# A change to a kernel

A Trainium2 kernel in raw Bass. Each change is traced through the code before it is run; then its result is given, and at the end why.

## The inputs

From the reference program:

~~~python
kernel_name = 'mk_lm_tower_d2_tok_ids256_r4_93718d'
~~~

The reference program's inputs, by name, type and shape:

~~~text
x: int32 [32, 512]
L0_tok_freq_bands: float32 [32]
L0_tok_w1: float32 [64, 128]
L0_tok_b1: float32 [128]
L0_tok_gamma: float32 [128]
L0_tok_beta: float32 [128]
L0_tok_w2: float32 [128, 64]
L0_tok_b2: float32 [64]
L0_attn_w_qkv: float32 [64, 192]
L0_attn_b_qkv: float32 [192]
L0_attn_w_proj: float32 [64, 64]
L0_attn_b_proj: float32 [64]
L0_ffn_router_w: float32 [8, 64]
L0_ffn_w1: float32 [8, 64, 64]
L0_ffn_b1: float32 [8, 64]
L0_ffn_w2: float32 [8, 64, 64]
L0_ffn_b2: float32 [8, 64]
L1_attn_Wqkv: float32 [64, 192]
L1_attn_bqkv: float32 [192]
L1_ffn_Wr: float32 [64, 8]
L1_ffn_br: float32 [8]
L1_ffn_W1: float32 [8, 64, 64]
L1_ffn_b1: float32 [8, 64]
L1_ffn_g1: float32 [8, 64]
L1_ffn_be1: float32 [8, 64]
L1_ffn_m1: float32 [8, 64]
L1_ffn_v1: float32 [8, 64]
L1_ffn_W2: float32 [8, 64, 64]
L1_ffn_b2: float32 [8, 64]
L1_ffn_g2: float32 [8, 64]
L1_ffn_be2: float32 [8, 64]
L1_ffn_m2: float32 [8, 64]
L1_ffn_v2: float32 [8, 64]
L1_ffn_Wo: float32 [8, 64, 64]
L1_ffn_bo: float32 [8, 64]
~~~

## The kernel

This version passes the check below. Parts that the changes do not touch are left out, as marked.

~~~python
from contextlib import ExitStack
import numpy as np
import concourse.bass as bass
from concourse import mybir
F32 = mybir.dt.float32
F32R = mybir.dt.float32r
BF16 = mybir.dt.bfloat16
I32 = mybir.dt.int32
ALU = mybir.AluOpType
ACT = mybir.ActivationFunctionType
AX = mybir.AxisListType.X
NB, T, D = 32, 512, 64
NP = NB // 2
HID = 2 * D
NF = D // 2
NE = 8
EP = NE // 2
NH, DH = 8, 8
KW, DIL = 31, 2
TG = T // DIL
QT = 32
NT = TG // QT
WIN = 64
# ... lines 24 to 27 left out
def window_start(t):
    return min(max(t * QT - KW // 2, 0), TG - WIN)
# ... lines 30 to 38 left out
def constants():
# ... lines 40 to 55 left out
    for half in range(2):
        for r in range(128):
            p = half * 128 + r
            first = min(max(p - KW // 2, 0), TG - KW) - window_start(p // QT)
# ... lines 60 to 69 left out
        for part in range(2):
# ... lines 71 to 76 left out
def allocate(nc, ctx):
    s = Buffers()
    def sb(name, shape, dt=F32):
        return ctx.enter_context(nc.sbuf_tensor(name, shape, dt))
    s.const = sb("const", [128, CONST_COLS])
# ... lines 82 to 91 left out
    s.a0_w = sb("a0_w", [128, 3, 128])
# ... lines 93 to 122 left out
def const(s, name, rows=128):
    at, n = CONST_AT[name]
    return s.const[0:rows, at:at + n]
def col(s, name, k=0):
    return s.cols[:, COLS[name] + k:COLS[name] + k + 1]
# ... lines 128 to 131 left out
def prepare(nc, s, a):
    with ExitStack() as ctx:
        def sb(name, shape, dt=F32):
            return ctx.enter_context(nc.sbuf_tensor(name, shape, dt))
        def sem(name):
            return ctx.enter_context(nc.semaphore(name))
# ... lines 138 to 158 left out
        ps = [ctx.enter_context(nc.psum_tensor(f"prep_ps{n}", [128, 512], F32)) for n in range(6)]
# ... lines 160 to 166 left out
        half = [lo, up]
# ... lines 168 to 215 left out
        def _(sp):
            sp.dma_start(x_in[:], a["x"]).then_inc(x_loaded, 16)
            sp.dma_start(s.const[:], a["const"]).then_inc(const_loaded, 16)
# ... lines 219 to 232 left out
        def _(te):
            te.wait_ge(const_loaded, 16)
            te.wait_ge(dve, 1)
            for c in range(4):
                nc.tensor.transpose(ps[0][:, c * NB:(c + 1) * NB], signal[:, c * 128:(c + 1) * 128],
                                    const(s, "ident", NB)[:, 0:NB]).then_inc(pe, 1)
# ... lines 239 to 244 left out
            nc.tensor.transpose(ps[2][:, 0:NB], sincos[:].rearrange("p a b -> p (a b)"),
                                const(s, "ident", NB)[:, 0:NB]).then_inc(pe, 1)
            nc.tensor.transpose(ps[3][0:NF, 0:NB], mag[:], const(s, "ident", NB)[:, 0:NB]).then_inc(pe, 1)
            te.wait_ge(dve, 21)
            nc.tensor.matmul(ps[4][:, 0:NB], w1m[:], mag_t[:], start=True, stop=True).then_inc(pe, 1)
            te.wait_ge(loaded, 16 * len(loads))
            nc.tensor.matmul(ps[5][:, 0:1], s.a0_wp[:], col(s, "a0_bv"), start=True, stop=True).then_inc(pe, 1)
        @block.vector
        def _(ve):
            n = [0]
            def step(ins):
                ins.then_inc(dve, 1)
# ... lines 257 to 298 left out
            wm = const(s, "winmask").rearrange("p (a w) -> p a w", a=2)
            for hf in range(2):
                step(v.tensor_copy(s.winmask[:, hf, :, :], wm[:, hf, :].unsqueeze(1).broadcast_to([128, NH, WIN])))
            step(v.tensor_copy(s.ident_b[:], const(s, "ident")))
            ve.wait_ge(pe, 12)
            step(v.tensor_tensor(col(s, "a0_bp"), ps[5][:, 0:1], col(s, "a0_bp"), ALU.add))
            def split(high, low, whole):
                step(v.tensor_copy(high, whole))
                step(v.tensor_tensor(low, whole, high.bitcast(F32), ALU.subtract))
# ... lines 308 to 313 left out
            step(v.tensor_scalar(bn[:, 0, :], cols4(s, "f1_v1"), BN_EPS, None, ALU.add))
            step(v.tensor_scalar(bn[:, 1, :], cols4(s, "f1_v2"), BN_EPS, None, ALU.add))
            step(v.tensor_scalar(v2row[:], v2row[:], BN_EPS, None, ALU.add))
# ... lines 317 to 320 left out
            for k in range(2):
                m = f"{k + 1}"
                step(v.tensor_tensor(cols4(s, "f1_g" + m), cols4(s, "f1_g" + m), bn[:, k, :], ALU.mult))
                step(v.tensor_tensor(bn[:, 2 + k, :], cols4(s, "f1_b" + m), cols4(s, "f1_m" + m), ALU.subtract))
                step(v.tensor_tensor(bn[:, 2 + k, :], bn[:, 2 + k, :], cols4(s, "f1_g" + m), ALU.mult))
                step(v.tensor_tensor(cols4(s, "f1_be" + m), cols4(s, "f1_be" + m), bn[:, 2 + k, :], ALU.add))
            step(v.tensor_tensor(g2row[:], g2row[:], v2row[:], ALU.mult))
            step(v.tensor_tensor(s.f1_w2[:].rearrange("p a b -> p (a b)"), s.f1_w2[:].rearrange("p a b -> p (a b)"), g2row[:], ALU.mult))
            for ep in range(EP):
                for c in range(2):
                    step(v.scalar_tensor_tensor(out=s.f1_wdup[:, ep, c, :], in0=s.f1_wo[:, ep, :], scalar=s.cols[:, COLS["f1_be2"] + ep:COLS["f1_be2"] + ep + 1],
                                                in1=bo[:, ep, :], op0=ALU.mult, op1=ALU.add))
            step(v.tensor_scalar(cols4(s, "f1_be2"), cols4(s, "f1_be2"), -1.0, None, ALU.mult))
# ... lines 334 to 337 left out
CREDITS = 16
def done(n):
    return n + (1 + CREDITS)
def give_credits(eng, *semaphores):
    for sem in semaphores:
        eng.sem_inc(sem, CREDITS)
def row(t, n):
    return t[:, bass.ds(n, 1), :].rearrange("p a b -> p (a b)")
class Step:
    def __init__(self, turn, offset, unroll):
        self.turn, self.offset, self.unroll = turn, offset, unroll
        self.n = turn * unroll + offset
        self.k = offset % unroll
    def of(self, size):
        return self.turn * (self.unroll // size) + self.offset // size
def staggered(eng, count, unroll, *stages):
    most = max(lead for lead, _ in stages)
    for n in range(-most, 0):
        for lead, stage in stages:
            if n + lead >= 0:
                stage(Step(0, n + lead, unroll))
    turns = count // unroll - 1
    with eng.Fori(0, turns) as turn:
        for k in range(unroll):
            for lead, stage in stages:
                stage(Step(turn, k + lead, unroll))
    for k in range(unroll):
        for lead, stage in stages:
            if k + lead < unroll:
                stage(Step(turns, k + lead, unroll))
def pool_copy(nc, s, out, in_):
    ones = s.one[:] if len(in_.shape) == 2 else s.one[:].unsqueeze(2)
    return nc.gpsimd.tensor_tensor(out, in_, ones.broadcast_to(in_.shape), ALU.mult)
def spectral_norm(nc, s):
    with ExitStack() as ctx:
        def sb(name, shape, dt=F32):
            return [ctx.enter_context(nc.sbuf_tensor(f"sn_{name}{k}", shape, dt)) for k in range(4)]
        def ps(name):
            return [ctx.enter_context(nc.psum_tensor(f"sn_{name}{k}", [128, T], F32)) for k in range(4)]
        def sem(name):
            return ctx.enter_context(nc.semaphore("sn_" + name))
        wh, wl = sb("wh", [128, HID], F32R), sb("wl", [128, HID], F32R)
        sq, ln, rstd = sb("sq", [128, T]), sb("ln", [128, T]), sb("rstd", [128, T])
        hid, var = ps("hid"), ps("var")
# ... lines 382 to 384 left out
        def _(pool):
            give_credits(pool, s_wh)
            def weights(at):
# ... lines 388 to 391 left out
                nc.gpsimd.tensor_tensor(wh[k][:], s.w1s[:], phase.broadcast_to([128, HID]), ALU.mult).then_inc(s_wh, 1)
            staggered(nc.gpsimd, NB, 4, (0, weights))
        @block.tensor
        def _(te):
            give_credits(te, s_hid, s_var)
# ... lines 397 to 402 left out
            def variance(at):
                n, k = at.n, at.k
                te.wait_ge(s_sq, done(n))
                te.wait_ge(s_ln, done(n - 4))
                nc.tensor.matmul(var[k][:], const(s, "mean128"), sq[k][:], start=True, stop=True).then_inc(s_var, 1)
            staggered(nc.tensor, NB, 4, (1, variance), (3, hidden))
        @block.scalar
        def _(sc):
            sc.preload_act_table_set("natural_log_exp_and_others")
            give_credits(sc, s_sq, s_ln, s_rstd)
            def squares(at):
                n, k = at.n, at.k
                sc.wait_ge(s_hid, done(n))
                sc.wait_ge(s_var, done(n - 4))
                nc.scalar.activation(sq[k][:], hid[k][:], ACT.Square, bias=s.tok_bias[:, bass.ds(n, 1)]).then_inc(s_sq, 1)
            def logarithm(at):
                n, k = at.n, at.k
                sc.wait_ge(s_var, done(n))
                sc.wait_ge(s_rstd, done(n - 4))
                nc.scalar.activation(ln[k][:], var[k][:], ACT.Ln, bias=s.eps[:]).then_inc(s_ln, 1)
            def root(at):
                n, k = at.n, at.k
                sc.wait_ge(s_ln, done(n))
                sc.wait_ge(s_z, done(n - 4))
                nc.scalar.activation(rstd[k][:], ln[k][:], ACT.Exp, scale=-0.5).then_inc(s_rstd, 1)
            staggered(nc.scalar, NB, 4, (2, squares), (1, logarithm), (0, root))
        @block.vector
        def _(ve):
            give_credits(ve, s_z, s_wl)
            def low(at):
                n, k = at.n, at.k
                ve.wait_ge(s_wh, done(n))
                ve.wait_ge(s_hid, done(n - 4))
                nc.vector.scalar_tensor_tensor(out=wl[k][:], in0=s.w1s[:], scalar=s.phase[:, bass.ds(n, 1)], in1=wh[k][:].bitcast(F32),
                                               op0=ALU.mult, op1=ALU.subtract).then_inc(s_wl, 1)
            def normalise(at):
                n, k = at.n, at.k
# ... lines 440 to 446 stand in the diff
        y = [ctx.enter_context(nc.psum_tensor(f"to_y{k}", [128, T], F32)) for k in range(4)]
        s_g, s_y, s_h = [ctx.enter_context(nc.semaphore("to_" + x)) for x in ("g", "y", "h")]
        block = ctx.enter_context(nc.Block())
        @block.scalar
        def _(sc):
            give_credits(sc, s_g)
            def gelu(at):
                sc.wait_ge(s_y, done(at.n - 4))
                nc.scalar.activation(g[at.k][:], s.z[:, bass.ds(at.n * 2, 2), :], ACT.Gelu, scale=col(s, "gamma"),
                                     bias=col(s, "beta")).then_inc(s_g, 1)
            staggered(nc.scalar, NP, 4, (0, gelu))
        @block.tensor
        def _(te):
            give_credits(te, s_y)
            def product(at):
                te.wait_ge(s_g, done(at.n))
                te.wait_ge(s_h, done(at.n - 4))
                nc.tensor.matmul(y[at.k][0:64, :], s.tok_w2[:], g[at.k][:, 0, :], start=True, stop=True)
                nc.tensor.matmul(y[at.k][64:128, :], s.tok_w2[:], g[at.k][:, 1, :], start=True, stop=True).then_inc(s_y, 1)
            staggered(nc.tensor, NP, 4, (0, product))
        @block.vector
        def _(ve):
            give_credits(ve, s_h)
            def bias(at):
                ve.wait_ge(s_y, done(at.n))
                nc.vector.tensor_scalar(row(s.h, at.n), y[at.k][:], col(s, "tok_b2"), None, ALU.add).then_inc(s_h, 1)
            staggered(nc.vector, NP, 4, (0, bias))
def layer_norm(nc, s, tag, features=False):
    with ExitStack() as ctx:
        def sb(name):
            return [ctx.enter_context(nc.sbuf_tensor(f"{tag}_{name}{k}", [128, T], F32)) for k in range(4)]
        sq, ln, rstd = sb("sq"), sb("ln"), sb("rstd")
        cen, var = [[ctx.enter_context(nc.psum_tensor(f"{tag}_{x}{k}", [128, T], F32)) for k in range(4)] for x in ("cen", "var")]
        s_cen, s_sq, s_var, s_ln, s_rstd, s_z, s_feat = [ctx.enter_context(nc.semaphore(f"{tag}_s_{x}"))
                                                         for x in ("cen", "sq", "var", "ln", "rstd", "z", "feat")]
        block = ctx.enter_context(nc.Block())
        @block.tensor
        def _(te):
            give_credits(te, s_cen, s_var)
            def centre(at):
                te.wait_ge(s_z, done(at.n - 4))
                nc.tensor.matmul(cen[at.k][:], const(s, "center"), row(s.h, at.n), start=True, stop=True).then_inc(s_cen, 1)
            def variance(at):
                te.wait_ge(s_sq, done(at.n))
                te.wait_ge(s_ln, done(at.n - 4))
                nc.tensor.matmul(var[at.k][:], const(s, "mean64"), sq[at.k][:], start=True, stop=True).then_inc(s_var, 1)
            staggered(nc.tensor, NP, 4, (1, variance), (3, centre))
        @block.scalar
        def _(sc):
            sc.preload_act_table_set("natural_log_exp_and_others")
            give_credits(sc, s_sq, s_ln, s_rstd)
# ... lines 498 to 501 left out
            def logarithm(at):
                sc.wait_ge(s_var, done(at.n))
                sc.wait_ge(s_rstd, done(at.n - 4))
                nc.scalar.activation(ln[at.k][:], var[at.k][:], ACT.Ln, bias=s.eps[:]).then_inc(s_ln, 1)
            def root(at):
                sc.wait_ge(s_ln, done(at.n))
                sc.wait_ge(s_z, done(at.n - 4))
                nc.scalar.activation(rstd[at.k][:], ln[at.k][:], ACT.Exp, scale=-0.5).then_inc(s_rstd, 1)
            staggered(nc.scalar, NP, 4, (2, squares), (1, logarithm), (0, root))
        @block.vector
        def _(ve):
            give_credits(ve, s_z)
            def normalise(at):
                ve.wait_ge(s_rstd, done(at.n))
                nc.vector.tensor_tensor(row(s.z, at.n), cen[at.k][:], rstd[at.k][:], ALU.mult).then_inc(s_z, 1)
            staggered(nc.vector, NP, 4, (0, normalise))
        @block.gpsimd
        def _(pool):
            if features:
                give_credits(pool, s_feat)
                def add(at):
                    pool.wait_ge(s_z, done(at.n))
                    pool.wait_ge(s_feat, done(at.n - 1))
                    nc.gpsimd.tensor_tensor(s.feat[:], s.feat[:], row(s.z, at.n), ALU.add).then_inc(s_feat, 1)
                staggered(nc.gpsimd, NP, 4, (0, add))
def neighbourhood_attention(nc, s):
    with ExitStack() as ctx:
        def sb(name, shape, dt=F32, n=2):
            return [ctx.enter_context(nc.sbuf_tensor(f"na_{name}{k}", shape, dt)) for k in range(n)]
        def ps(name, n=1):
            return [ctx.enter_context(nc.psum_tensor(f"na_{name}{k}", [128, 512], F32)) for k in range(n)]
        def sem(name):
            return ctx.enter_context(nc.semaphore("na_" + name))
        zt = sb("zt", [128, T])
        q = sb("q", [128, 2, 2, TG])
        kk = sb("k", [128, 2, TG])
        kblk = [s.z[:, NP + NH * k:NP + NH * k + NH, :].rearrange("p h (two t) -> p h two t", two=2) for k in range(2)]
        v = sb("v", [128, 2 * NT, 2, NH // 2, 18])
        diff, e = sb("diff", [128, NH * WIN]), sb("e", [128, NH * WIN])
        rowmax = sb("rowmax", [128, NH])
        et = sb("et", [128, NH // 2, 128])
# ... lines 543 to 557 stand in the diff
            for t in q:
                nc.gpsimd.memset(t[:], 0.0).then_inc(s_zero, 1)
            for t in v:
                nc.gpsimd.memset(t[:], 0.0).then_inc(s_zero, 1)
            pool.wait_ge(s_zero, 4)
            for t in v:
                nc.gpsimd.tensor_tensor(t[:, :, :, :, 16:18].rearrange("p a b c d -> p (a b c) d"),
                                        t[:, :, :, :, 16:18].rearrange("p a b c d -> p (a b c) d"),
                                        const(s, "vmask")[:, 16:18].unsqueeze(1).broadcast_to([128, 2 * NT * NH, 2]), ALU.add).then_inc(s_zero, 1)
            give_credits(pool, s_zt)
# ... lines 568 to 574 stand in the diff
        def _(te):
# ... lines 576 to 598 stand in the diff
                par, half, b = group(at)
                te.wait_ge(s_diff, done(at.n - 2))
                if at.k % 8 == 0:
                    te.wait_ge(s_k, done(at.of(8)))
                bank = p_s[at.k % 2]
                nc.tensor.matmul(bank[:, 0:NH * WIN], s.ident_b[:], s.winmask[:, half, :, :], start=True, stop=False, skip_group_check=True)
                for c in range(4):
                    t = 4 * half + c
                    w = window_start(t)
                    mm = nc.tensor.matmul(bank[QT * c:QT * c + QT, 0:NH * WIN], q[at.k // 8][:, b, par, t * QT:t * QT + QT],
                                          kblk[at.k // 8][:, :, par, w:w + WIN], start=False, stop=True, skip_group_check=True)
                mm.then_inc(s_score, 1)
            def transposes(at):
                te.wait_ge(s_e, done(at.n))
                te.wait_ge(s_etd, done(at.n - 2))
                for c in range(NH // 2):
                    mm = nc.tensor.transpose(p_t[at.k % 2][0:2 * WIN, c * 128:c * 128 + 128],
                                             e[at.k % 2][:, c * 2 * WIN:(c + 1) * 2 * WIN], const(s, "ident"))
                mm.then_inc(s_et, 1)
# ... lines 618 to 634 stand in the diff
                    te.wait_ge(s_otd, done(at.of(2)))
                    te.wait_ge(s_h, done(i - 1))
                    nc.tensor.matmul(p_out[:], s.a0_wp[:], ot[at.k // 8][:].rearrange("p a b -> p (a b)"), start=True, stop=True).then_inc(s_out, 1)
            staggered(nc.tensor, 8 * NP, 16, (9, scores), (6, transposes), (4, values), (2, turn), (0, project), (16, prepare_pair))
# ... lines 639 to 656 stand in the diff
                nc.scalar.activation(e[at.k % 2][:], diff[at.k % 2][:], ACT.Exp, scale=float(DH) ** -0.5).then_inc(s_e, 1)
            def fetch(at):
                sc.wait_ge(s_et, done(at.n))
                sc.wait_ge(s_o, done(at.n - 2))
                nc.scalar.activation(et[at.k % 2][0:2 * WIN, :, :].rearrange("p a b -> p (a b)"), p_t[at.k % 2][0:2 * WIN, :], ACT.Copy).then_inc(s_etd, 1)
            def fetch_output(at):
                if at.k % 2 == 1:
                    par, half, _ = group(at)
# ... lines 665 to 693 stand in the diff
                    if part == 5:
                        ins.then_inc(s_k, 1)
            def maximum(at):
                ve.wait_ge(s_score, done(at.n))
                sc_ = p_s[at.k % 2][:, 0:NH * WIN].rearrange("p (h w) -> p h w", h=NH)
                nc.vector.tensor_reduce(rowmax[at.k % 2][:], sc_, AX, ALU.max).then_inc(s_max, 1)
                ve.wait_ge(s_max, done(at.n))
                ve.wait_ge(s_e, done(at.n - 2))
                nc.vector.tensor_tensor(diff[at.k % 2][:].rearrange("p (h w) -> p h w", h=NH), sc_,
                                        rowmax[at.k % 2][:].unsqueeze(2).broadcast_to([128, NH, WIN]), ALU.subtract).then_inc(s_diff, 1)
# ... lines 704 to 710 stand in the diff
                nc.vector.tensor_tensor(on[at.k // 2 % 2][:, b, :].rearrange("p (c h d) -> p c h d", c=NH // 2, h=2),
                                        o[:, :, 0:16].rearrange("p c (h d) -> p c h d", h=2),
                                        rden[at.k % 2][:].unsqueeze(3).broadcast_to([128, NH // 2, 2, DH]), ALU.mult).then_inc(s_on, 1)
            def residual(at):
                if at.k % 8 == 7:
                    i = at.of(8)
                    ve.wait_ge(s_out, done(i))
# ... lines 718 to 724 stand in the diff
            return ctx.enter_context(nc.sbuf_tensor("ro_" + name, shape, dt))
        groups = NP * 4 * 2
        zt = [sb(f"zt{k}", [128, T]) for k in range(4)]
        logits, best, masked, picked, other = [sb(x, [128, groups, NE]) for x in ("logits", "best", "masked", "picked", "other")]
        first, second, top, total = [sb(x, [128, groups]) for x in ("first", "second", "top", "total")]
        p_l = [ctx.enter_context(nc.psum_tensor(f"ro_p{k}", [128, 4, 128], F32)) for k in range(4)]
        s_zt, s_l, s_ld, s_v, s_e = [ctx.enter_context(nc.semaphore("ro_" + x)) for x in ("s_zt", "s_l", "s_ld", "s_v", "s_e")]
        block = ctx.enter_context(nc.Block())
        def wide(t):
            return t[:].unsqueeze(2).broadcast_to([128, groups, NE])
        @block.gpsimd
        def _(pool):
            give_credits(pool, s_zt)
            def copy(at):
                pool.wait_ge(s_l, done(at.n - 4))
                pool_copy(nc, s, zt[at.k][:], row(s.z, at.n)).then_inc(s_zt, 1)
            staggered(nc.gpsimd, NP, 4, (0, copy))
        @block.tensor
        def _(te):
            give_credits(te, s_l)
            def product(at):
                te.wait_ge(s_zt, done(at.n))
                te.wait_ge(s_ld, done(at.n - 4))
                for c in range(4):
                    mm = nc.tensor.matmul(p_l[at.k][:, c, :], zt[at.k][:, c * 128:c * 128 + 128], s.moe_wr[:], start=True, stop=True)
                mm.then_inc(s_l, 1)
            staggered(nc.tensor, NP, 4, (0, product))
        @block.scalar
        def _(sc):
            sc.preload_act_table_set("natural_log_exp_and_others")
            sc.wait_ge(s_v, 11)
            nc.scalar.activation(masked[:], masked[:], ACT.Exp).then_inc(s_e, 1)
        @block.vector
        def _(ve):
            give_credits(ve, s_ld)
            all_logits = logits[:].rearrange("p (i g) e -> p i (g e)", i=NP)
            def fetch(at):
                ve.wait_ge(s_l, done(at.n))
                nc.vector.tensor_copy(row(all_logits, at.n).rearrange("p (c n) -> p c n", c=4), p_l[at.k][:, :, 0:2 * NE]).then_inc(s_ld, 1)
            staggered(nc.vector, NP, 4, (0, fetch))
            ve.wait_ge(s_ld, done(NP - 1))
            n = [0]
            def step(ins):
                ins.then_inc(s_v, 1)
# ... lines 769 to 771 left out
            rank = const(s, "rank").unsqueeze(1).broadcast_to([128, groups, NE])
            step(v.tensor_reduce(first[:], logits[:], AX, ALU.max))
            step(v.tensor_tensor(best[:], logits[:], wide(first), ALU.is_equal))
            step(v.tensor_tensor(best[:], best[:], rank, ALU.mult))
            step(v.tensor_reduce(top[:], best[:], AX, ALU.max))
            step(v.tensor_tensor(best[:], best[:], wide(top), ALU.is_equal))
            step(v.scalar_tensor_tensor(out=masked[:], in0=best[:], scalar=-3.0e38, in1=logits[:], op0=ALU.mult, op1=ALU.add))
            step(v.tensor_reduce(second[:], masked[:], AX, ALU.max))
            step(v.tensor_tensor(picked[:], masked[:], wide(second), ALU.is_equal))
            step(v.tensor_tensor(picked[:], picked[:], rank, ALU.mult))
            step(v.tensor_reduce(top[:], picked[:], AX, ALU.max))
            step(v.tensor_tensor(masked[:], logits[:], wide(first), ALU.subtract))
            step(v.tensor_tensor(picked[:], picked[:], wide(top), ALU.is_equal))
            step(v.tensor_tensor(picked[:], picked[:], best[:], ALU.add))
            ve.wait_ge(s_e, 1)
            step(v.tensor_tensor(other[:], picked[:], masked[:], ALU.mult))
            step(v.tensor_reduce(total[:], other[:], AX, ALU.add))
            step(v.reciprocal(total[:], total[:]))
            step(v.tensor_tensor(other[:], other[:], wide(total), ALU.mult))
# ... lines 791 to 793 left out
def stack_high(nc, s, zs, zrow):
    return pool_copy(nc, s, zs[:], zrow.unsqueeze(1).broadcast_to([128, 2, T]))
# ... lines 796 to 798 left out
def mixture_of_experts(nc, s):
    with ExitStack() as ctx:
        def sb(name, shape, dt=F32, n=2):
            return [ctx.enter_context(nc.sbuf_tensor(f"me_{name}{k}", shape, dt)) for k in range(n)]
        def ps(name, n=2):
            return [ctx.enter_context(nc.psum_tensor(f"me_{name}{k}", [128, T], F32)) for k in range(n)]
# ... lines 805 to 807 left out
        p_1, p_c, p_y, p_t = ps("p1"), ps("pc"), ps("py"), ps("pt", 1)[0]
        s_zero, s_ctin, s_high, s_low, s_hz, s_t, s_ct, s_w1, s_c, s_g, s_gw, s_w2, s_h = [
            ctx.enter_context(nc.semaphore("me_" + x)) for x in ("zero", "ctin", "high", "low", "hz", "t", "ct", "w1", "c", "g", "gw", "w2", "h")]
# ... lines 811 to 814 left out
        def _(pool):
            for t in ct:
                nc.gpsimd.memset(t[:].bitcast(F32), 0.0).then_inc(s_zero, 1)
            give_credits(pool, s_ctin, s_high, s_hz)
            def prepare(at):
                if at.k % 8 == 0:
                    i, k = at.of(8), at.k // 8
# ... lines 822 to 825 left out
                    nc.gpsimd.tensor_tensor(row(s.h, i), row(s.h, i), row(s.z, i), ALU.add).then_inc(s_hz, 1)
            staggered(nc.gpsimd, 8 * NP, 16, (0, prepare))
        @block.tensor
        def _(te):
            give_credits(te, s_t, s_w1, s_c, s_w2)
            te.wait_ge(s_zero, 2)
            def turn(at):
                if at.k % 8 == 0:
                    i = at.of(8)
                    te.wait_ge(s_ctin, done(i))
                    te.wait_ge(s_ct, done(i - 1))
                    for c in range(4):
                        mm = nc.tensor.transpose(p_t[0:4 * NE, c * 128:c * 128 + 128], ct_in[at.k // 8][:, c * 4 * NE:(c + 1) * 4 * NE], const(s, "ident"))
                    mm.then_inc(s_t, 1)
            def first(at):
                b, ep = where(at)
                if at.k % 8 == 0:
                    te.wait_ge(s_low, done(at.of(8)))
# ... lines 844 to 847 left out
            def spread(at):
                b, ep = where(at)
                if at.k % 8 == 0:
                    te.wait_ge(s_ct, done(at.of(8)))
                te.wait_ge(s_gw, done(at.n - 2))
                nc.tensor.matmul(p_c[at.k % 2][:], s.pick[:, b, ep, :], ct[at.k // 8][:], start=True, stop=True).then_inc(s_c, 1)
            def bias(at):
                if at.k % 8 == 0:
                    te.wait_ge(s_h, done(at.of(8) - 2))
# ... lines 857 to 864 left out
            staggered(nc.tensor, 8 * NP, 16, (4, first), (3, spread), (2, bias), (1, second), (10, turn))
        @block.scalar
        def _(sc):
            give_credits(sc, s_ct, s_g)
            def gelu(at):
# ... lines 870 to 872 left out
                nc.scalar.activation(g[at.k % 4][:], p_1[at.k % 2][:], ACT.Gelu, bias=col(s, "moe_b1", ep)).then_inc(s_g, 1)
            def fetch(at):
                if at.k % 8 == 0:
                    sc.wait_ge(s_t, done(at.of(8)))
                    sc.wait_ge(s_c, done(at.n - 9))
                    sc.wait_ge(s_w2, done(at.n - 9))
                    nc.scalar.activation(ct[at.k // 8][0:4 * NE, :], p_t[0:4 * NE, :], ACT.Copy).then_inc(s_ct, 1)
# ... lines 880 to 882 left out
        def _(ve):
            give_credits(ve, s_low, s_gw, s_h)
            def low(at):
# ... lines 886 to 890 left out
            def weigh(at):
# ... lines 892 to 894 left out
                nc.vector.tensor_tensor(gw[at.k % 4][:], p_c[at.k % 2][:], g[at.k % 4][:], ALU.mult).then_inc(s_gw, 1)
            def residual(at):
                if at.k % 8 == 7:
# ... lines 898 to 900 left out
                    nc.vector.tensor_tensor(row(s.h, i), p_y[at.k // 8][:], row(s.h, i), ALU.add).then_inc(s_h, 1)
            staggered(nc.vector, 8 * NP, 16, (2, weigh), (0, residual), (12, low))
def decayed_attention(nc, s):
    with ExitStack() as ctx:
        def sb(name, shape, dt=F32, n=4):
            return [ctx.enter_context(nc.sbuf_tensor(f"da_{name}{k}", shape, dt)) for k in range(n)]
        def ps(name, n=1):
            return [ctx.enter_context(nc.psum_tensor(f"da_{name}{k}", [128, T], F32)) for k in range(n)]
        zt = sb("zt", [128, T])
        zs = sb("zs", [128, 2, T], F32R)
        qh, ql, kk = sb("qh", [128, T], F32R), sb("ql", [128, T], F32R), sb("k", [128, T], F32R)
# ... lines 912 to 915 left out
        p_q, p_k, p_v, p_s, p_o = ps("pq")[0], ps("pk")[0], ps("pv")[0], ps("ps", 3), ps("po", 2)
        bank = [p_s[0][:, 0:width[0]], p_s[1][:, 0:width[1]], p_s[2][:, 0:width[2]], p_s[2][:, width[2]:width[2] + width[3]]]
        s_zt, s_high, s_low, s_qk, s_kh, s_kl, s_v, s_vt, s_s, s_sm, s_o, s_h, s_qh = [
            ctx.enter_context(nc.semaphore("da_" + x)) for x in ("s_zt", "high", "low", "qk", "kh", "kl", "v", "s_vt", "s", "sm", "o", "h", "s_qh")]
        block = ctx.enter_context(nc.Block())
        @block.gpsimd
        def _(pool):
            give_credits(pool, s_zt, s_high)
            def prepare(at):
                i = at.of(2)
                if at.k % 2 == 0:
                    pool.wait_ge(s_v, done(i - 4))
                    pool.wait_ge(s_qk, done(at.n - 7))
                    pool_copy(nc, s, zt[at.k // 2][:], row(s.z, i)).then_inc(s_zt, 1)
# ... lines 930 to 932 left out
        def _(te):
            give_credits(te, s_qk, s_v, s_s, s_o)
            def queries_keys(at):
# ... lines 936 to 938 left out
                for c, p in enumerate((p_q, p_k)):
                    nc.tensor.matmul(p[:], s.a1_qkh[:, c, :], z, start=True, stop=False)
                    mm = nc.tensor.matmul(p[:], s.a1_qkl[:, c, :], z, start=False, stop=True)
                mm.then_inc(s_qk, 1)
            def values(at):
                if at.k % 2 == 0:
# ... lines 945 to 947 left out
                    for c in range(4):
                        mm = nc.tensor.matmul(p_v[:, c * 128:c * 128 + 128], zt[at.k // 2][:, c * 128:c * 128 + 128], s.a1_wv[:], start=True, stop=True)
                    mm.then_inc(s_v, 1)
            def scores(at):
                te.wait_ge(s_kl, done(at.n))
                te.wait_ge(s_sm, done(4 * at.n - 1))
                for j in range(4):
                    keys = kk[at.k % 4][:, 128 * j:128 * j + 128]
                    nc.tensor.matmul(bank[j], keys, qh[at.k % 4][:, 128 * j:], start=True, stop=False, skip_group_check=True)
                    mm = nc.tensor.matmul(bank[j], keys, ql[at.k % 4][:, 128 * j:], start=False, stop=True, skip_group_check=True)
                    if j != 2:
                        mm.then_inc(s_s, 1)
            def outputs(at):
                b = at.k % 2
                te.wait_ge(s_sm, done(4 * at.n + 3))
                if b == 0:
                    te.wait_ge(s_vt, done(at.of(2)))
                    te.wait_ge(s_h, done(at.of(2) - 2))
                for j in range(4):
                    mm = nc.tensor.matmul(p_o[at.k // 2 % 2][64 * b:64 * b + 64, 128 * j:], vt[at.k // 2][:, j, 64 * b:64 * b + 64], sm[at.k % 2][j],
                                          start=(j == 0), stop=(j == 3), skip_group_check=True)
                mm.then_inc(s_o, 1)
            staggered(nc.tensor, NB, 8, (6, queries_keys), (6, values), (3, scores), (1, outputs))
        @block.scalar
        def _(sc):
            give_credits(sc, s_qh, s_kh)
            def high(at):
                sc.wait_ge(s_qk, done(at.n))
                sc.wait_ge(s_s, done(3 * at.n - 10))
                nc.scalar.activation(qh[at.k % 4][:], p_q[:], ACT.Identity, bias=col(s, "a1_bq")).then_inc(s_qh, 1)
                nc.scalar.activation(kk[at.k % 4][:], p_k[:], ACT.Identity, bias=col(s, "a1_bk")).then_inc(s_kh, 1)
            staggered(nc.scalar, NB, 8, (5, high))
        @block.vector
        def _(ve):
            give_credits(ve, s_low, s_kl, s_vt, s_sm, s_h)
            def low(at):
                ve.wait_ge(s_high, done(at.of(2)))
                stack_low(nc, zs[at.k // 2], row(s.z, at.of(2)), at.k % 2).then_inc(s_low, 1)
            def split(at):
# ... lines 987 to 991 left out
                nc.vector.scalar_tensor_tensor(out=kk[at.k % 4][up, :], in0=p_k[up, :], scalar=s.cols[up, COLS["a1_bk"]:COLS["a1_bk"] + 1],
                                               in1=kk[at.k % 4][up, :].bitcast(F32), op0=ALU.add, op1=ALU.subtract).then_inc(s_kl, 1)
            def values(at):
                if at.k % 2 == 0:
                    ve.wait_ge(s_v, done(at.of(2)))
                    ve.wait_ge(s_o, done(at.n - 7))
                    nc.vector.tensor_tensor(vt[at.k // 2], p_v[:].rearrange("p (c n) -> p c n", c=4),
                                            s.a1_bv[:].rearrange("p a b -> p (a b)").unsqueeze(1).broadcast_to([128, 4, 128]), ALU.add).then_inc(s_vt, 1)
            def decay(at):
                ve.wait_ge(s_o, done(at.n - 2))
                for j in range(4):
                    ve.wait_ge(s_s, done(3 * at.n + min(j, 2)))
                    nc.vector.tensor_tensor(sm[at.k % 2][j], bank[j], const(s, "decay")[:, 0:width[j]], ALU.mult).then_inc(s_sm, 1)
            def residual(at):
                if at.k % 2 == 1:
                    ve.wait_ge(s_o, done(at.n))
                    h = row(s.h, at.of(2))
                    nc.vector.tensor_tensor(h, p_o[at.k // 2 % 2][:], h, ALU.add).then_inc(s_h, 1)
            staggered(nc.vector, NB, 8, (7, low), (5, split), (5, values), (2, decay), (0, residual))
def soft_router(nc, s):
    with ExitStack() as ctx:
        def sb(name, shape):
            return ctx.enter_context(nc.sbuf_tensor("sr_" + name, shape, F32))
# ... lines 1015 to 1017 left out
        ps = [ctx.enter_context(nc.psum_tensor(f"sr_p{k}", [128, 4, 128], F32)) for k in range(6)]
        s_p, s_v, s_a = [ctx.enter_context(nc.semaphore("sr_" + x)) for x in ("pe", "dve", "act")]
        block = ctx.enter_context(nc.Block())
        @block.tensor
        def _(te):
            for c in range(4):
                nc.tensor.matmul(ps[0][:, c, :], s.feat[:, c * 128:c * 128 + 128], s.f1_wr[:], start=True, stop=True).then_inc(s_p, 1)
# ... lines 1025 to 1027 left out
                    nc.tensor.matmul(ps[1 + ep][:, c, :], wide_w[:, c, 2 * ep:2 * ep + 2, :].rearrange("p a b -> p (a b)"), const(s, "ident"),
                                     start=True, stop=True).then_inc(s_p, 1)
# ... lines 1030 to 1034 left out
        def _(sc):
# ... lines 1036 to 1038 left out
            for ep in range(EP):
                sc.wait_ge(s_p, 4 + 4 * (ep + 1))
                nc.scalar.activation(s.f1_w[:, ep, :], ps[1 + ep][:].rearrange("p a b -> p (a b)"), ACT.Copy).then_inc(s_a, 1)
            sc.wait_ge(s_p, 24)
            nc.scalar.activation(s.f1_r, ps[5][:].rearrange("p a b -> p (a b)"), ACT.Copy).then_inc(s_a, 1)
        @block.vector
        def _(ve):
            n = [0]
            def step(ins):
                ins.then_inc(s_v, 1)
# ... lines 1049 to 1063 left out
def soft_experts(nc, s, out):
    with ExitStack() as ctx:
        def sb(name, shape, dt=F32, n=2):
            return [ctx.enter_context(nc.sbuf_tensor(f"se_{name}{k}", shape, dt)) for k in range(n)]
        def ps(name, n=2):
            return [ctx.enter_context(nc.psum_tensor(f"se_{name}{k}", [128, T], F32)) for k in range(n)]
# ... lines 1070 to 1072 left out
        p_1, p_2, p_y, p_t = ps("p1"), ps("p2"), ps("py"), ps("pt", 1)[0]
        s_high, s_low, s_hr, s_w1, s_a1, s_w2, s_a2, s_wo, s_res, s_t, s_rows, *s_out = [
            ctx.enter_context(nc.semaphore("se_" + x)) for x in ("high", "low", "hr", "w1", "s_a1", "w2", "s_a2", "wo", "s_res", "t", "s_rows", "out0", "out1")]
# ... lines 1076 to 1079 left out
        def _(pool):
            give_credits(pool, s_high, s_hr)
            def prepare(at):
                if at.k % 8 == 0:
# ... lines 1084 to 1086 left out
                    nc.gpsimd.tensor_tensor(row(s.h, i), row(s.h, i), s.f1_r, ALU.add).then_inc(s_hr, 1)
            staggered(nc.gpsimd, 8 * NP, 16, (0, prepare))
        @block.tensor
        def _(te):
            give_credits(te, s_w1, s_w2, s_wo, s_t)
            def first(at):
                b, ep = where(at)
                if at.k % 8 == 0:
                    te.wait_ge(s_low, done(at.of(8)))
# ... lines 1096 to 1104 left out
            def third(at):
                b, ep = where(at)
                te.wait_ge(s_a2, done(at.n))
                if at.k % 8 == 0:
                    te.wait_ge(s_res, done(at.of(8) - 2))
                nc.tensor.matmul(p_y[at.k // 8][64 * b:64 * b + 64, :], s.f1_wo[:, ep, :], a2[at.k % 4][:], start=(ep == 0), stop=(ep == EP - 1),
                                 skip_group_check=True).then_inc(s_wo, 1)
            def turn(at):
                if at.k % 8 == 7:
# ... lines 1114 to 1116 left out
                    for c in range(4):
                        mm = nc.tensor.transpose(p_t[:, c * 128:c * 128 + 128], res[at.k // 8][:, c::4], const(s, "ident"))
                    mm.then_inc(s_t, 1)
            staggered(nc.tensor, 8 * NP, 16, (7, first), (5, second), (3, third), (1, turn))
        @block.scalar
        def _(sc):
            give_credits(sc, s_a1, s_rows)
            def relu(at):
# ... lines 1125 to 1127 left out
                nc.scalar.activation(a1[at.k % 4][:], p_1[at.k % 2][:], ACT.Relu, scale=col(s, "f1_g1", ep), bias=col(s, "f1_be1", ep)).then_inc(s_a1, 1)
            def fetch(at):
                if at.k % 8 == 7:
                    i = at.of(8)
                    sc.wait_ge(s_t, done(i))
                    sc.wait_ge(s_out[at.k // 8], at.of(16) * 16 + 16)
                    nc.scalar.activation(rows[at.k // 8][:].rearrange("p b t c -> p t b c"), p_t[:].rearrange("p (t b c) -> p t b c", t=4, b=2),
                                         ACT.Copy).then_inc(s_rows, 1)
            staggered(nc.scalar, 8 * NP, 16, (6, relu), (0, fetch))
        @block.vector
        def _(ve):
            give_credits(ve, s_low, s_a2, s_res)
            def low(at):
# ... lines 1141 to 1145 left out
            def weigh(at):
# ... lines 1147 to 1149 left out
                nc.vector.scalar_tensor_tensor(out=a2[at.k % 4][:], in0=p_2[at.k % 2][:], scalar=col(s, "f1_be2", ep), in1=s.f1_w[:, ep, :],
                                               op0=ALU.max, op1=ALU.mult).then_inc(s_a2, 1)
            def residual(at):
                if at.k % 8 == 7:
# ... lines 1154 to 1157 left out
                    nc.vector.tensor_tensor(res[at.k // 8][:], p_y[at.k // 8][:], row(s.h, i), ALU.add).then_inc(s_res, 1)
            staggered(nc.vector, 8 * NP, 16, (4, weigh), (2, residual), (12, low))
        @block.sync
        def _(sp):
            for x in s_out:
                sp.sem_inc(x, 16)
# ... lines 1164 to 1168 left out
            for x in s_out:
                sp.wait_ge(x, 16 * (1 + NP // 2))
# ... lines 1171 to 1204 left out
~~~

## The check

Each version is built for the chip and then run in the instruction-level simulator with its race detector on. The run must end, and the outputs must be finite and agree with the reference within bounds. A version can fail by a data race, a semaphore race, a deadlock, NaN or inf, wrong values, a read of memory that it has not written, or a refusal by the build. The simulator fills memory that was never written with NaN and refuses most reads of bytes that still belong to an earlier tile.

## Change 1, to the kernel above

~~~diff
--- before.py
+++ after.py
@@ -440,7 +440,7 @@
                 ve.wait_ge(s_rstd, done(n))
                 nc.vector.scalar_tensor_tensor(out=row(s.z, n), in0=hid[k][:], scalar=s.tok_bias[:, bass.ds(n, 1)],
                                                in1=rstd[k][:], op0=ALU.add, op1=ALU.mult).then_inc(s_z, 1)
-            staggered(nc.vector, NB, 4, (3, low), (0, normalise))
+            staggered(nc.vector, NB, 4, (4, low), (0, normalise))
 def tokenizer_output(nc, s):
     with ExitStack() as ctx:
         g = [ctx.enter_context(nc.sbuf_tensor(f"to_g{k}", [128, 2, T], F32)) for k in range(4)]
@@ -543,15 +543,17 @@
         rden = sb("rden", [128, NH // 2, 2])
         on = sb("on", [128, 2, D])
         ot = sb("ot", [128, 2, TG])
-        p_s, p_t, p_o, p_prep, p_ot, p_out = ps("ps", 2), ps("pt", 2), ps("po")[0], ps("pprep")[0], ps("pot")[0], ps("pout")[0]
+        p_s, p_t, p_prep, p_out, (po_bank,) = ps("ps", 2), ps("pt", 2), ps("pprep", 2), ps("pout")[0], ps("po")
+        p_o = [po_bank[:, 128 * k:128 * k + 72] for k in range(2)]
+        p_ot = po_bank[:, 256:384]
         s_zt, s_prep, s_prepd, s_k, s_score, s_max, s_diff, s_e, s_et, s_etd, s_o, s_rden, s_on, s_ot, s_otd, s_out, s_h, s_zero = [
             sem(x) for x in ("zt", "prep", "prepd", "k", "score", "max", "diff", "e", "et", "etd", "o", "rden", "on", "ot", "otd", "out", "h", "zero")]
         block = ctx.enter_context(nc.Block())
-        PREP = 6
+        PREP = 4
         def group(at):
             g = at.k % 8
             return g // 4, g // 2 % 2, g % 2
-        def uses(i, part):
+        def product(i, part):
             return i * PREP + part
         @block.gpsimd
         def _(pool):
@@ -568,7 +570,7 @@
             def copy(at):
                 if at.k % 8 == 0:
                     i = at.of(8)
-                    pool.wait_ge(s_k, done(i - 2))
+                    pool.wait_ge(s_prep, done(product(i - 2, PREP - 1)))
                     pool_copy(nc, s, zt[at.k // 8][:], row(s.z, i)).then_inc(s_zt, 1)
             staggered(nc.gpsimd, 8 * NP, 16, (0, copy))
         @block.tensor
@@ -576,23 +578,22 @@
             give_credits(te, s_prep, s_score, s_et, s_o, s_ot, s_out)
             te.wait_ge(s_zero, 6)
             def prepare_pair(at):
-                part = at.k % 8
-                if part >= PREP:
+                if at.k % 2:
                     return
-                b = at.k // 8
+                part, b = at.k // 2 % PREP, at.k // 8
                 i = at.of(8)
                 if part == 0:
                     te.wait_ge(s_zt, done(i))
-                te.wait_ge(s_prepd, done(uses(i, part) - 1))
+                te.wait_ge(s_prepd, done(product(i, part) - 2))
+                bank = p_prep[part % 2]
                 if part < 2:
-                    mm = nc.tensor.matmul(p_prep[:], s.a0_w[:, part, :], zt[b][:], start=True, stop=True)
+                    mm = nc.tensor.matmul(bank[:], s.a0_w[:, 1 - part, :], zt[b][:], start=True, stop=True)
                 else:
                     for c in range(4):
-                        par, t = divmod(4 * (part - 2) + c, NT)
-                        first = par + DIL * window_start(t)
-                        window = zt[b][:, first:first + DIL * (WIN - 1) + 1:DIL]
-                        for head in range(2):
-                            mm = nc.tensor.matmul(p_prep[64 * head:64 * head + WIN, c * 128:c * 128 + 128], window, s.a0_w[:, 2, :],
+                        for half in range(2):
+                            first = part - 2 + DIL * window_start(4 * half + c)
+                            window = zt[b][:, first:first + DIL * (WIN - 1) + 1:DIL]
+                            mm = nc.tensor.matmul(bank[WIN * half:WIN * half + WIN, c * 128:c * 128 + 128], window, s.a0_w[:, 2, :],
                                                   start=True, stop=True, skip_group_check=True)
                 mm.then_inc(s_prep, 1)
             def scores(at):
@@ -618,17 +619,17 @@
             def values(at):
                 par, half, b = group(at)
                 te.wait_ge(s_etd, done(at.n))
-                te.wait_ge(s_on, done(at.n - 1))
+                te.wait_ge(s_on, done(at.n - 2))
                 for c in range(NH // 2):
                     for t in range(4):
-                        mm = nc.tensor.matmul(p_o[QT * t:QT * t + QT, c * 18:c * 18 + 18], et[at.k % 2][0:2 * WIN, c, QT * t:QT * t + QT],
+                        mm = nc.tensor.matmul(p_o[at.k % 2][QT * t:QT * t + QT, c * 18:c * 18 + 18], et[at.k % 2][0:2 * WIN, c, QT * t:QT * t + QT],
                                               v[at.k // 8][0:2 * WIN, par * NT + 4 * half + t, b, c, :], start=True, stop=True)
                 mm.then_inc(s_o, 1)
             def turn(at):
                 if at.k % 2 == 1:
                     te.wait_ge(s_on, done(at.n))
                     te.wait_ge(s_otd, done(at.of(2) - 1))
-                    nc.tensor.transpose(p_ot[:, 0:128], on[at.k // 2 % 2][:].rearrange("p a b -> p (a b)"), const(s, "ident")).then_inc(s_ot, 1)
+                    nc.tensor.transpose(p_ot, on[at.k // 2 % 2][:].rearrange("p a b -> p (a b)"), const(s, "ident")).then_inc(s_ot, 1)
             def project(at):
                 if at.k % 8 == 7:
                     i = at.of(8)
@@ -639,18 +640,33 @@
         @block.scalar
         def _(sc):
             sc.preload_act_table_set("natural_log_exp_and_others")
-            give_credits(sc, s_e, s_etd, s_otd)
+            give_credits(sc, s_e, s_etd, s_otd, s_prepd)
             sc.wait_ge(s_zero, 6)
-            def queries(at):
-                if at.k % 8 == 0:
-                    i = at.of(8)
-                    sc.wait_ge(s_prep, done(uses(i, 0)))
-                    sc.wait_ge(s_score, done(at.n - 9))
+            def fetch_prepared(at):
+                if at.k % 2:
+                    return
+                part, i, k = at.k // 2 % PREP, at.of(8), at.k // 8
+                bank = p_prep[part % 2]
+                sc.wait_ge(s_prep, done(product(i, part)))
+                if part == 0:
+                    sc.wait_ge(s_k, done(i - 2))
+                    ins = nc.scalar.activation(kk[k][:], bank[:].rearrange("p (t two) -> p two t", two=2), ACT.Identity, bias=col(s, "a0_bk"))
+                elif part == 1:
+                    sc.wait_ge(s_score, done(i * 8 - 9))
                     for b in range(2):
                         half = slice(64 * b, 64 * b + 64)
-                        ins = nc.scalar.activation(q[at.k // 8][half, b, :, :], p_prep[half, :].rearrange("p (t two) -> p two t", two=2), ACT.Identity,
+                        ins = nc.scalar.activation(q[k][half, b, :, :], bank[half, :].rearrange("p (t two) -> p two t", two=2), ACT.Identity,
                                                    bias=s.cols[half, COLS["a0_bq"]:COLS["a0_bq"] + 1])
-                    ins.then_inc(s_prepd, 1)
+                else:
+                    if part == 2:
+                        sc.wait_ge(s_o, done(i * 8 - 9))
+                    for half in range(2):
+                        first = (part - 2) * NT + 4 * half
+                        for head in range(2):
+                            values = bank[WIN * half:WIN * half + WIN, :].rearrange("p (a d) -> p a d", d=2 * DH)[:, :, DH * head:DH * head + DH]
+                            out = v[k][WIN * head:WIN * head + WIN, first:first + 4, :, :, DH * head:DH * head + DH]
+                            ins = nc.scalar.activation(out.rearrange("p a b c d -> p (a b c) d"), values, ACT.Copy)
+                ins.then_inc(s_prepd, 1)
             def exponential(at):
                 sc.wait_ge(s_diff, done(at.n))
                 sc.wait_ge(s_et, done(at.n - 2))
@@ -665,29 +681,17 @@
                     sc.wait_ge(s_ot, done(at.of(2)))
                     if at.k % 8 == 1:
                         sc.wait_ge(s_out, done(at.of(8) - 2))
-                    nc.scalar.activation(ot[at.k // 8][:, par, half * 128:half * 128 + 128], p_ot[:, 0:128], ACT.Copy).then_inc(s_otd, 1)
-            staggered(nc.scalar, 8 * NP, 16, (7, exponential), (5, fetch), (1, fetch_output), (15, queries))
+                    nc.scalar.activation(ot[at.k // 8][:, par, half * 128:half * 128 + 128], p_ot, ACT.Copy).then_inc(s_otd, 1)
+            staggered(nc.scalar, 8 * NP, 16, (7, exponential), (5, fetch), (1, fetch_output), (15, fetch_prepared))
         @block.vector
         def _(ve):
-            ve.sem_inc(s_prepd, CREDITS)
             give_credits(ve, s_max, s_diff, s_k, s_rden, s_on, s_h)
             ve.wait_ge(s_zero, 6)
-            def prepare_pair(at):
+            def keys_by_head(at):
                 part, i, b = at.k % 8, at.of(8), at.k // 8
-                if part == 1:
-                    ve.wait_ge(s_prep, done(uses(i, 1)))
-                    nc.vector.tensor_scalar(kk[b][:], p_prep[:].rearrange("p (t two) -> p two t", two=2), col(s, "a0_bk"), None, ALU.add)\
-                        .then_inc(s_prepd, 1)
-                elif 2 <= part < PREP:
-                    ve.wait_ge(s_prep, done(uses(i, part)))
-                    if part == 2:
-                        ve.wait_ge(s_o, done(i * 8 - 9))
-                    out = v[b][0:2 * WIN, 4 * (part - 2):4 * (part - 1), :, :, 0:16].rearrange("p a b c d -> p (a b c) d")
-                    nc.vector.tensor_tensor(out, p_prep[0:2 * WIN, :].rearrange("p (a d) -> p a d", d=16),
-                                            const(s, "vmask", 2 * WIN)[:, 0:16].unsqueeze(1).broadcast_to([2 * WIN, 32, 16]), ALU.mult).then_inc(s_prepd, 1)
                 if 2 <= part < 6:
                     if part == 2:
-                        ve.wait_ge(s_prepd, done(uses(i, 1)))
+                        ve.wait_ge(s_prepd, done(product(i, 0)))
                         ve.wait_ge(s_score, done(i * 8 - 9))
                     for h in (2 * part - 4, 2 * part - 3):
                         ins = nc.vector.tensor_scalar(kblk[b][:, h, :, :], kk[b][:], const(s, "headmask")[:, h:h + 1], None, ALU.mult)
@@ -704,7 +708,7 @@
             def normalise(at):
                 _, _, b = group(at)
                 ve.wait_ge(s_o, done(at.n))
-                o = p_o[:, 0:72].rearrange("p (c d) -> p c d", c=NH // 2)
+                o = p_o[at.k % 2].rearrange("p (c d) -> p c d", c=NH // 2)
                 nc.vector.reciprocal(rden[at.k % 2][:], o[:, :, 16:18]).then_inc(s_rden, 1)
                 ve.wait_ge(s_rden, done(at.n))
                 ve.wait_ge(s_ot, done(at.of(2) - 2))
@@ -718,7 +722,7 @@
                     h = row(s.h, i).rearrange("p (t two) -> p two t", two=2)
                     nc.vector.scalar_tensor_tensor(out=h, in0=p_out[:].rearrange("p (two t) -> p two t", two=2), scalar=col(s, "a0_bp"),
                                                    in1=h, op0=ALU.add, op1=ALU.add).then_inc(s_h, 1)
-            staggered(nc.vector, 8 * NP, 16, (8, maximum), (3, normalise), (0, residual), (15, prepare_pair))
+            staggered(nc.vector, 8 * NP, 16, (8, maximum), (3, normalise), (0, residual), (15, keys_by_head))
 def route(nc, s):
     with ExitStack() as ctx:
         def sb(name, shape, dt=F32):
~~~

### Trace

1. Hunks in order.
- H1, `spectral_norm`: the VectorE lead of `low` goes from 3 to 4; touches `wl`, `s_wh`, `s_hid`, `s_wl`, `s_z`.
- H2: `p_prep` becomes two banks; `p_o[0]`, `p_o[1]` and `p_ot` become columns 0:72, 128:200 and 256:384 of one tensor `po_bank`; `PREP` 6 to 4; `uses` renamed `product`.
- H3: GpSimd `copy` into `zt` waits on `s_prep` instead of `s_k`.
- H4: TensorE `prepare_pair` runs on even k, bank `p_prep[part % 2]`, waits `s_prepd` two products back, keys first.
- H5: `values` writes `p_o[at.k % 2]`, waits `s_on` at n-2; `turn` writes `p_ot`.
- H6: ScalarE `fetch_prepared` evacuates all four products into `kk`, `q`, `v`, and gives the `s_prepd` credits.
- H7: `fetch_output` reads `p_ot`; VectorE keeps only the `kblk` part as `keys_by_head`; its `s_prepd` credits go.
- H8, H9: `normalise` reads `p_o[at.k % 2]`; the stage list is renamed.

2. PSUM space. `ps` gives [128, 512] fp32, one 2 KiB bank each: `p_s` 2, `p_t` 2, `p_prep` 2, `p_out` 1, `po_bank` 1 = 8 banks, which fits exactly.

3. Credits. `done(n)` = n+17. `s_prepd` used to receive `ve.sem_inc(s_prepd, CREDITS)`; it now receives 16 once from ScalarE, and every increment comes from ScalarE. `done(-2)` = 15 is met by the credits, so product 0 starts. The increments are single-sourced.

4. H1: does lead 4 deadlock? The VectorE prologue is low(0..3), then low(m+4), normalise(m). low(4) waits `s_hid >= done(0)` and `s_wh >= done(4)`. The TensorE order from `(1, variance), (3, hidden)` is hidden(0), hidden(1), variance(0), hidden(2), variance(1), hidden(3), variance(2), hidden(4). hidden(4) reuses `hid[0]` after normalise(0), which follows low(4); low(4) needs only hidden(0) and weights(4). The waits of `hidden` and `weights` are in left-out lines (388-391, 397-402). `wl[0]` is overwritten only after `s_hid` done(0). In the tail `k + lead < unroll` never holds for lead 4, and the loop's last trip covers low(28..31). No cycle shows in the printed lines.

5. H3: `zt[b]` is read only by the TensorE products. copy(i) waits `done(product(i-2, 3))`, the last product of pair i-2. For i=0: done(-5) = 12, met by the credits. For i=2: done(3) = 20, four products finished. MATMULs complete in program order (Trainium skill, "TensorE: Matmul & The Clock Gate"), so the increment on the last one covers the group.

6. H4/H6, banks and indices. `part = at.k // 2 % 4`: k = 0, 2, 4, 6 give 0..3; k = 8..14 repeat with b=1. Product p uses bank p%2 and waits `s_prepd` done(p-2), the evacuation of that bank's previous product. Part 0 uses `a0_w[:, 1, :]` and goes to `kk` with `a0_bk`; part 1 uses `a0_w[:, 0, :]` and goes to `q`, the same pairing as before. For parts 2 and 3, par = part-2, t = 4*half+c; the largest `first` is 1+2*192 = 385, slice end 385+127 = 512, in range. ScalarE reads `bank[64*half:+64]` as 32 groups of 16, takes 8 columns per head and writes `v[k][64*head:+64, first:first+4, :, :, 8*head:+8]`: 4*2*4 = 32 groups. The other 8 columns stay at the `memset` zero, replacing the `vmask` multiply. For half differing from head the input starts at partition 0 and the output at 64, or the reverse; the Trainium skill does not say that ScalarE refuses this.

7. `kk`, `q`, `v` reuse. `kk[k]` waits `s_k` done(i-2), raised at part 5 after the last `kblk` read. `q[k]` waits `s_score` done(8i-9), the last score of pair i-2; `v[k]` waits `s_o` done(8i-9). `scores(8i)` waits only `s_k` done(i), which follows product (i,0), not the `q` write at (i,1). On TensorE, prepare_pair for product (i,3) runs at loop step 8i+6-16 = 8i-10 and waits `s_prepd` done(product(i,1)); scores(8i) runs at step 8i-9, later, so `q` is covered. `values(8i)` runs at step 8i-4; prepare (i+1,1) at step 8i+10-16 = 8i-6 waits done(product(i,3)), covering `v`. For the last pair i=15, no prepare follows; values(120) waits `s_etd` done(120), and on ScalarE fetch(120) at step 115 comes after fetch_prepared(126) at step 111, increments on the same FIFO queue. That is a same-engine order only, a possible weak point.

8. H5/H8: is `po_bank` touched by two engines at once? All three views lie in one 2 KiB bank and span 128 partitions, so all four quadrants. The Trainium skill, "PSUM — Partial Sum Buffer", states that two engines on the same bank and quadrant collide even at disjoint columns, and that guards go by bank, not address.
- values(0) writes `p_o[0]`, raises `s_o` to 17. normalise(0) waits done(0) = 17 and reads `p_o[0]` with `reciprocal` and `tensor_tensor`.
- The TensorE prologue runs values(0) at step -4, then prepare_pair(12), then at step -3 scores(6), transposes(3), values(1).
- values(1) waits `s_etd` done(1) and `s_on` done(-1) = 16, met by the credits. Before the change it waited done(0), the end of normalise(0).
- Is normalise(0) ordered before values(1) indirectly? VectorE step -3 is maximum(5), normalise(0), keys_by_head(12). scores(6) waits `s_diff` done(4), from maximum(4) at step -4, earlier than normalise(0). transposes(3) waits `s_e` done(3) and `s_etd` done(1), resting on maximum(3). prepare_pair(12) waits ScalarE's fetch_prepared(8), whose `s_k` wait done(-1) is credit. None reaches normalise(0).
- Is values(1) ordered before normalise(0)? normalise(0) waits only `s_o` done(0), `s_rden`, `s_ot` done(-2).
So the TensorE write to columns 128:200 and the VectorE read of columns 0:72 of one bank are unordered. A middle trip is alike: values(61) waits `s_on` done(59) while normalise(60) reads. The last is values(127) against normalise(126).

9. H7: `p_ot` in the same bank. turn(1) waits `s_on` done(1), so it follows normalise(1), but normalise(2) waits only `s_o` done(2), raised by values(2) at step -2, before turn(1) at step -1: a PE write against a VectorE read. fetch_output(1) on ScalarE reads `p_ot` after `s_ot` done(0), unordered against values(4) and normalise(2). More conflicts on the same bank, all later than step 8.

10. Accumulation bits in `po_bank`: every matmul there has `start=True, stop=True` and nothing accumulates; clearing bits leaves data, so values survive.

11. Removed VectorE block: its waits on `s_prep` and `s_o` done(8i-9) reappear on ScalarE. The `s_k` wait dropped from GpSimd reappears before the `kk` write. keys_by_head(i) waits product (i,0), issued by ScalarE at the same lead 15, two steps earlier, so no cycle forms.

12. Weighing. Space, credits and indices close. The unordered TensorE write and VectorE read of `po_bank` in step 8 has no ordering wait on any schedule and is met at values(1) against normalise(0), ahead of the `p_ot` conflicts and of the last-pair order in step 7. A refusal of the partition-shifted activation is not supported by any printed line. The forecast is a PSUM bank conflict reported as a data race.

Verdict before the run: it fails with a data race (chance of passing: 17 in 100).

### Result

The version failed with a data race.

~~~text
PsumBankConflict: PSUM bank conflict (core 0): DVE READ(na_po0) and the earlier PE WRITE(na_po0) both use PSUM bank 7, partitions 0-31, and nothing orders them: the earlier instruction is PE instruction #268 and engine DVE is only synchronized with PE instructions through #250.
Prior Instruction I-1466 :  PE Matmult wait:S[na_on]>=16 out=[dt.float32@na_po0_set+128:[[512, 32], [1, 18]]] in=[dt.float32@na_v0_set+72:[[2304, 128], [1, 18]], dt.float32@na_et1_set:[[512, 128], [1, 32]]] start_tensor_calc=True stop_tensor_calc=True tile_size=(128, 32) tile_position=(0, 0) 
Current Instruction I-3034 : DVE Reciprocal wait:S[na_o]>=17 out=[dt.float32@na_rden0_set:[[8, 128], [1, 8]]] in=[dt.float32@na_po0_set+16:[[512, 128], [18, 4], [1, 2]]]  update:S[na_rden]++1
Prior Instruction Traceback:
  File
~~~

## Trying a fix

Step 8 found it: PE #268, waiting `na_on`>=16 and writing `na_po0`+128, is `values(1)`; the `Reciprocal`, waiting `na_o`>=17 and synchronized through #250, is `normalise(0)`. The traceback is cut. A repair must serialise every `po_bank` access, step 9's `p_ot` included, since no bank is free.

~~~diff
--- before.py
+++ after.py
@@ -620,5 +620,6 @@
                 par, half, b = group(at)
                 te.wait_ge(s_etd, done(at.n))
-                te.wait_ge(s_on, done(at.n - 2))
+                te.wait_ge(s_on, done(at.n - 1))
+                te.wait_ge(s_otd, done(at.of(2) - 1))
                 for c in range(NH // 2):
                     for t in range(4):
@@ -637,5 +638,5 @@
                     te.wait_ge(s_h, done(i - 1))
                     nc.tensor.matmul(p_out[:], s.a0_wp[:], ot[at.k // 8][:].rearrange("p a b -> p (a b)"), start=True, stop=True).then_inc(s_out, 1)
-            staggered(nc.tensor, 8 * NP, 16, (9, scores), (6, transposes), (4, values), (2, turn), (0, project), (16, prepare_pair))
+            staggered(nc.tensor, 8 * NP, 16, (9, scores), (6, transposes), (3, turn), (4, values), (0, project), (16, prepare_pair))
         @block.scalar
         def _(sc):
@@ -683,5 +684,5 @@
                         sc.wait_ge(s_out, done(at.of(8) - 2))
                     nc.scalar.activation(ot[at.k // 8][:, par, half * 128:half * 128 + 128], p_ot, ACT.Copy).then_inc(s_otd, 1)
-            staggered(nc.scalar, 8 * NP, 16, (7, exponential), (5, fetch), (1, fetch_output), (15, fetch_prepared))
+            staggered(nc.scalar, 8 * NP, 16, (7, exponential), (5, fetch), (3, fetch_output), (15, fetch_prepared))
         @block.vector
         def _(ve):
~~~

For odd n the bank now passes in one chain: `values(n)`, `normalise(n)`, `turn(n)`, `fetch_output(n)`, `values(n+1)`. For even n, `values(n+1)` waits for `normalise(n)`. At step n-3 `fetch_output(n)` needs `turn(n)`, now issued ahead of `values(n+1)` in that step, and, through `fetch(n+2)` ahead of it, `transposes(n+2)` and `values(n)`, both issued at n-4, so the new wait closes no cycle. `values(0)` needs `s_otd` 16, met by credits. The remaining risk is a later fault: the last pair's `v` order or the partition-shifted copies. Chance of passing: 83 in 100.

The patched version passed the check.

The pass confirms that the three hunks together close the reported race and step 9's conflicts in the simulator; the patched version was not run on a chip. No edit was run alone. The patch cures the fault but gives up the overlap of `values(n+1)` with `normalise(n)`, so the second `p_o` buffer gains none. "must serialise every `po_bank` access" is too strong: returning `p_prep` to one bank would free a bank.

## Why change 1 failed

The rule, from the Trainium skill, "PSUM — Partial Sum Buffer": two engines may not use one bank and quadrant unordered, even at disjoint columns. In the original kernel `values` waited `s_on` `done(at.n - 1)`, and `p_ot` had a bank of its own. On a chip an overlap raises `PSUM_COLLISION` and the reader mostly gets wrong data (not run).

The trace in hindsight. Step 8 decided it and named the reported pair. Three quotes are wrong in part. Step 7, "`scores(8i)` waits only `s_k` done(i)": it also waits `s_diff` done(8i-2). Step 7, "raised at part 5 after the last `kblk` read": the increment sits on the last write of `kblk`, which is the last read of `kk`. Step 9, "normalise(2) waits only `s_o` done(2)": it also waits `s_rden` done(2) and `s_ot` done(-1) = 16; neither orders it after turn(1). Step 4 rested on left-out waits; the patched version keeps lead 4 for `low` and passed. The build and the run accepted the partition-shifted activation of step 6. The `p_ot` conflicts of step 9 were not reported; the patched version orders them with the `s_otd` wait in `values`. The moves of `turn` and `fetch_output` keep that wait from a deadlock: at the old leads `values(n+1)` would wait on a `turn(n)` issued later in its own queue. The last-pair order of step 7 was left as it stood, and the check passed with it.

To carry over. When a PSUM tile is double-buffered and the producer's wait moves from n-1 to n-2, check that the two buffers lie in different banks or quadrants; column slices of one [128, 512] fp32 tensor share a bank, so accesses to them by different engines need an order, which the old wait gave. The same holds for any other tile placed in that bank, as `p_ot` was.
